# A change to a kernel

A Trainium2 kernel in Tile. Each change is traced through the code before it is run; then its result is given, and at the end why.

## The inputs

From the reference program:

~~~python
kernel_name = 'mk_decoder_postln_d1_seqx_r4_0be323'
~~~

The reference program's inputs, by name, type and shape:

~~~text
x: float32 [16, 256, 256]
ctx_1024: float32 [16, 256, 256]
L0_attn_A: float32 [256]
L0_attn_B: float32 [256, 256]
L0_attn_W: float32 [256, 256]
L0_attn_b: float32 [256]
L0_xattn_Wq: float32 [256, 256]
L0_xattn_bq: float32 [256]
L0_xattn_Wk: float32 [256, 256]
L0_xattn_bk: float32 [256]
L0_xattn_Wv: float32 [256, 256]
L0_xattn_bv: float32 [256]
L0_xattn_Wo: float32 [256, 256]
L0_xattn_bo: float32 [256]
L0_ffn_router_w1: float32 [256, 128]
L0_ffn_router_w2: float32 [128, 16]
L0_ffn_w1: float32 [16, 256, 512]
L0_ffn_w2: float32 [16, 256, 512]
L0_ffn_w3: float32 [16, 512, 256]
~~~

## The kernel

This version passes the check below. Parts that the changes do not touch are left out, as marked.

~~~python
from contextlib import ExitStack
import concourse.bass as bass
import concourse.tile as tile
from concourse import mybir
from concourse.masks import make_identity
from concourse._compat import with_exitstack
F32 = mybir.dt.float32
F32R = mybir.dt.float32r
I32 = mybir.dt.int32
U32 = mybir.dt.uint32
AF = mybir.ActivationFunctionType
ALU = mybir.AluOpType
AX = mybir.AxisListType
PSUM = bass.MemoryType.PSUM
DRAM = bass.MemoryType.DRAM
P = 128
B, S, D = 16, 256, 256
H, DK = 16, 16
WINDOW = 50
E, DFF, RH = 16, 512, 128
CAP = 64
HALF = P // E
PAIRS = B // 2
EPS = 1e-5
# ... lines 25 to 34 stand in the diff
    while live:
        for g in list(live):
            try:
                next(g)
            except StopIteration:
                live.remove(g)
def chain(*gens):
    for g in gens:
        yield from g
@with_exitstack
def decoder_layer(ctx: ExitStack, tc: tile.TileContext, a: dict, out: bass.AP):
    nc = tc.nc
    const = ctx.enter_context(tc.tile_pool(name="const", bufs=1))
    small = ctx.enter_context(tc.tile_pool(name="small", bufs=4))
    dram = ctx.enter_context(tc.tile_pool(name="dram", bufs=1, space=DRAM))
    keep = ctx.enter_context(tc.tile_pool(name="keep", bufs=1))
    ps_m = ctx.enter_context(tc.tile_pool(name="ps_m", bufs=2, space=PSUM))
# ... lines 52 to 57 stand in the diff
    ident = const.tile([P, P], F32, name="ident")
    make_identity(nc, ident)
    identr = const.tile([P, P], F32R, name="identr")
    dve.tensor_copy(identr, ident)
    neghalf = const.tile([P, 4], F32, name="neghalf")
    pool.memset(neghalf, -0.5)
    mask = const.tile([P, 164], F32, name="mask")
    pool.memset(mask, 0.0)
    for half in range(2):
        rows = mask[64 * half : 64 * half + 64]
        for sign in (1, -1):
            pool.affine_select(
                out=rows, in_=rows, pattern=[[sign, 164]], compare_op=ALU.is_ge,
# ... lines 71 to 76 stand in the diff
    idx_g = const.tile([P, E, PAIRS], I32, name="idx_g")
    wgt = const.tile([P, E, PAIRS], F32, name="wgt")
    x2d = [dram.tile([2 * S, D], F32, name=f"x2d_{j}") for j in range(PAIRS)]
    accd = [dram.tile([2 * S, D], F32, name=f"accd_{j}") for j in range(PAIRS)]
    def layernorm(dst, y, n, name, last=False):
        st = small.tile([P, n, 6], F32, tag="st", name=f"st_{name}")
        mv = small.tile([P, n, 2], F32, tag="mv", name=f"mv_{name}")
        for c in range(n):
            dve.bn_stats(st[:, c, :], y[:, c, :])
            dve.bn_aggr(mv[:, c, :], st[:, c, :])
        ve = small.tile([P, n], F32, tag="ve", name=f"ve_{name}")
        pool.tensor_scalar(ve, mv[:, :, 1], EPS, None, ALU.add)
        rstd = small.tile([P, n], F32, tag="rstd", name=f"rstd_{name}")
        pool.tensor_tensor(rstd, ve, neghalf[:, :n], ALU.pow)
        if last:
            shift = small.tile([P, n], F32, tag="shift", name=f"shift_{name}")
            dve.scalar_tensor_tensor(shift, mv[:, :, 0], -1.0, rstd, ALU.mult, ALU.mult)
        for c in range(n):
            if last:
                act.activation(
                    dst[:, c, :], y[:, c, :], AF.Identity, bias=shift[:, c : c + 1],
                    scale=rstd[:, c : c + 1],
                )
            else:
                dve.tensor_scalar(
                    dst[:, c, :], y[:, c, :], mv[:, c, 0:1], rstd[:, c : c + 1],
# ... lines 103 to 127 stand in the diff
        rope = wf.tile([P, 2, 2, DK], F32, name="rope")
        WoT = wa.tile([P, 2, 2, D], F32R, name="WoT")
# ... lines 130 to 152 stand in the diff
            for c in range(2):
                for n, src in enumerate((kS[b % 2], qS[b % 2])):
                    nc.tensor.transpose(
                        ps[:, n, c * P : (c + 1) * P],
                        src[:, c, 2 * i : 2 * i + 2].rearrange("p h t d -> p (h t d)"), identr,
# ... lines 158 to 274 stand in the diff
                for c in range(2):
                    nc.tensor.transpose(
# ... lines 277 to 282 stand in the diff
            for c in range(2):
                dve.bn_stats(st[:, c, :], y[:, c, :])
                dve.bn_aggr(mv[:, c, :], st[:, c, :])
            return mv
        def deviation(mv, name):
            ve = small.tile([P, 2], F32, tag="ve", name=f"ve_{name}")
            pool.tensor_scalar(ve, mv[:, :, 1], EPS, None, ALU.add)
            rstd = small.tile([P, 2], F32, tag="rstd", name=f"rstd_{name}")
            pool.tensor_tensor(rstd, ve, neghalf[:, :2], ALU.pow)
            return rstd
        def centred(dst, y, mv, rstd):
            for c in range(2):
                dve.tensor_scalar(
# ... lines 296 to 302 stand in the diff
            hf = DK // 2
            nv, t1v, t2v = (t.rearrange("p c (h d) -> p c h d", d=DK) for t in (n, t1, t2))
            cos = rope[:, :, 0, :].unsqueeze(2).to_broadcast([P, 2, H, DK])
            sin = rope[:, :, 1, :].unsqueeze(2).to_broadcast([P, 2, H, DK])
            eng.tensor_tensor(t1v, nv, cos, ALU.mult)
            yield
# ... lines 309 to 468 stand in the diff
            else:
# ... lines 470 to 476 stand in the diff
            idx = keep.tile([P, CAP], U32, tag="idx", name=f"idx_{half}")
            cur = lg
            for r in range(CAP // 8):
                at = slice(8 * r, 8 * r + 8)
                dve.max(out=top[:, at], in_=cur)
                dve.max_index(out=idx[:, at], in_max=top[:, at], in_values=cur)
                if r < CAP // 8 - 1:
                    rest = keep.tile([P, S], F32, tag="rest", name=f"rest_{half}_{r}", bufs=2)
                    dve.match_replace(
                        out=rest, in_to_replace=top[:, at], in_values=cur, imm_value=LOWEST
                    )
                    cur = rest
                step += 1
                yield step, LATE
            nm = small.tile([P, 1], F32, tag="rm", name=f"rm_{half}")
            dve.tensor_scalar(nm, top[:, 0:1], -1.0, None, ALU.mult)
            ex = keep.tile([P, S], F32, tag="rest", name=f"ex_{half}", bufs=2)
            total = small.tile([P, 1], F32, tag="rt", name=f"rt_{half}")
            act.activation(ex, lg, AF.Exp, bias=nm, accum_out=total)
            pt = keep.tile([P, CAP], F32, tag="pt", name=f"pt_{half}")
            act.activation(pt, top, AF.Exp, bias=nm)
            yield step + 1, LATE
            rt = small.tile([P, 1], F32, tag="rr", name=f"rr_{half}")
            dve.reciprocal(rt, total)
            dve.tensor_scalar(pt, pt, rt, None, ALU.mult)
            sm = small.tile([P, 1], F32, tag="rs", name=f"rs_{half}")
            dve.tensor_reduce(sm, pt, AX.X, ALU.add)
            dve.tensor_scalar(sm, sm, 1e-9, None, ALU.add)
            rs = small.tile([P, 1], F32, tag="ri", name=f"ri_{half}")
            dve.reciprocal(rs, sm)
            yield step + 2, LATE
            twice = keep.tile([P, 2, 2, CAP], F32, tag="twice", name=f"twice_{half}")
            for i in range(2):
                dve.tensor_copy(twice[:, 0, i, :], idx)
# ... lines 511 to 523 stand in the diff
                        dst[rows, :, js].rearrange("p e j -> p j e"), ps[rows, :, i, :],
# ... lines 525 to 591 stand in the diff
                self.gen, self.start = gen, start
                self.at = next(gen)
            def go(self, step, slot):
                while self.at == (step - self.start, slot):
                    now, self.at = self.at, next(self.gen, None)
                    if self.at is None:
# ... lines 598 to 609 stand in the diff
        def slot(step, n):
# ... lines 611 to 633 stand in the diff
    gat = ctx.enter_context(tc.tile_pool(name="gat", bufs=4))
    wpools = [ctx.enter_context(tc.tile_pool(name=f"experts{i}", bufs=1)) for i in range(3)]
    big = ctx.enter_context(tc.tile_pool(name="big", bufs=2))
    mid = ctx.enter_context(tc.tile_pool(name="mid", bufs=3))
    ps_g = ctx.enter_context(tc.tile_pool(name="ps_g", bufs=2, space=PSUM))
    ps_x = ctx.enter_context(tc.tile_pool(name="ps_x", bufs=2, space=PSUM))
    raw_of, matrices, gathered = {}, {}, {}
    def load_expert(e):
        if e >= E:
            return
        r1 = raws.tile([P, 2, DFF], F32, tag="r1", name=f"r1_{e}")
        r2 = raws.tile([P, 2, DFF], F32, tag="r2", name=f"r2_{e}")
        r3 = raws.tile([P, 4, D], F32, tag="r3", name=f"r3_{e}")
# ... lines 647 to 650 left out
    def split_expert(e):
        if e >= E:
            return
        ws = []
        for i, r in enumerate(raw_of.pop(e)):
            w = wpools[e % 3].tile([P, 2] + list(r.shape[1:]), F32R, tag=f"w{i}", name=f"w{i}_{e}")
            ws.append(w)
            for k in range(2):
                n = r.shape[1] // 2
                at = slice(k * n, (k + 1) * n)
                split(w[:, 0, at], w[:, 1, at], r[:, at], act, dve)
                yield
        matrices[e] = ws
        load_expert(e + 2)
    def gather(e, j0, nj):
        xT = big.tile([P, 2, 2, nj * P], F32R, tag="xT", name=f"xT_{e}_{j0}")
        for h in range(nj // 2):
            ps = ps_x.tile([P, 2, 2 * P], F32, tag="x", name=f"ptr_{e}_{j0}_{h}")
            for n in range(2):
                j = j0 + 2 * h + n
                xg = gat.tile([P, D], F32, tag="xg", name=f"xg_{e}_{j}")
                pool.indirect_dma_start(
                    out=xg, out_offset=None, in_=x2d[j][:, :],
                    in_offset=bass.IndirectOffsetOnAxis(ap=idx_g[:, e, j : j + 1], axis=0),
                )
                for k in range(2):
                    nc.tensor.transpose(
                        ps[:, k, n * P : (n + 1) * P], xg[:, k * P : (k + 1) * P], ident
                    )
            at = slice(2 * h * P, 2 * (h + 1) * P)
            split(xT[:, 0, :, at], xT[:, 1, :, at], ps)
            yield
        gathered[e, j0] = xT
    def outputs(e, j0, nj, w3, hT):
        for h in range(nj // 2):
            py = ps_m.tile([P, 2, D], F32, tag="m", name=f"py_{e}_{j0}_{h}")
            for n in range(2):
                at = (2 * h + n) * P
                i = 0
                for f in range(4):
                    for l, r in PASSES:
                        nc.tensor.matmul(
                            py[:, n, :], hT[:, l, f, at : at + P], w3[:, r, f, :],
# ... lines 694 to 696 left out
            for n in range(2):
                j = j0 + 2 * h + n
                y = mid.tile([P, D], F32, tag="y", name=f"y_{e}_{j}", bufs=4)
                act.activation(y, py[:, n, :], AF.Copy, scale=wgt[:, e, j : j + 1])
                pool.indirect_dma_start(
                    out=accd[j][:, :],
                    out_offset=bass.IndirectOffsetOnAxis(ap=idx_g[:, e, j : j + 1], axis=0),
                    in_=y, in_offset=None, compute_op=ALU.add,
# ... lines 705 to 709 left out
    def hidden(e, j0, nj):
        xT = gathered.pop((e, j0))
        w1, w2, w3 = matrices[e]
        cols = nj * P
        hT = big.tile([P, 2, 4, cols], F32R, tag="hT", name=f"eh_{e}_{j0}")
        for f in range(4):
            pair = []
            for w, tag in ((w1, "g"), (w2, "u")):
                ps = ps_g.tile([P, cols], F32, tag=tag, name=f"p{tag}_{e}_{j0}_{f}")
                i = 0
                for k in range(2):
                    for l, r in PASSES:
                        nc.tensor.matmul(
                            ps, w[:, l, k, f * P : (f + 1) * P], xT[:, r, k, :],
# ... lines 724 to 726 left out
                pair.append(ps)
            gate = mid.tile([P, cols], F32, tag="gate", name=f"gate_{e}_{j0}_{f}")
            act.activation(gate, pair[0], AF.Silu)
            h = mid.tile([P, cols], F32, tag="h", name=f"h_{e}_{j0}_{f}")
            dve.tensor_tensor(h, gate, pair[1], ALU.mult)
            split(hT[:, 0, f, :], hT[:, 1, f, :], h)
            yield
            if f == 1 and waiting:
                yield from waiting.pop()
        waiting.append(outputs(e, j0, nj, w3, hT))
    def finish(j):
        x3 = mid.tile([P, 4, D], F32, tag="x3", name=f"x3_{j}", bufs=4)
# ... lines 739 to 750 left out
    for n, unit in enumerate(units):
        side = []
        if n + 1 < len(units):
            side.append(gather(*units[n + 1]))
        if n == 0:
            side += [split_expert(1), routing]
        elif n % 2 and splits:
            side.append(splits.pop(0))
        run(hidden(*unit), *side)
    run(*waiting)
def _rope():
    import numpy as np
    freq = 1.0 / 10000.0 ** (np.arange(0, DK, 2, dtype=np.float32) / np.float32(DK))
    ang = np.arange(S, dtype=np.float32)[:, None] * freq.astype(np.float32)[None, :]
# ... lines 765 to 768 left out
def kernel(**inputs):
# ... lines 770 to 772 left out
    def plain(name):
        return np.ascontiguousarray(inputs[name])
    def turned(name):
        return np.ascontiguousarray(np.swapaxes(np.asarray(inputs[name]), -1, -2))
    host = {
        "x": plain("x"),
        "xT": turned("x"),
        "ctxT": turned("ctx_1024"),
        "A": plain("L0_attn_A"),
        "BT": turned("L0_attn_B"),
# ... lines 783 to 811 left out
~~~

## The check

Each version is built for the chip and then run in the instruction-level simulator with its race detector on. The run must end, and the outputs must be finite and agree with the reference within bounds. A version can fail by a data race, a semaphore race, a deadlock, NaN or inf, wrong values, a read of memory that it has not written, or a refusal by the build. The simulator fills memory that was never written with NaN and refuses most reads of bytes that still belong to an earlier tile. Tile gives a tile its slot at its first write; tiles of one tag take their slots in the order in which the code first writes them, while other ready work may be reordered; a deadlock over slots is found when the kernel is built.

## Change 1, to the kernel above

~~~diff
--- before.py
+++ after.py
@@ -25,10 +25,8 @@
 MASKED = -float(2 ** 30)
 LOWEST = -3.0e38
 HIGHEST = 3.0e38
-AHEAD = 3
+LAG = 6
 KEYS = ((0, 114), (14, 178), (78, 242), (142, 256))
-PCOL = (0, 128 + 14, 384 + 78, 640 + 14)
-PAD = 768
 PASSES = ((0, 0), (0, 1), (1, 0))
 def run(*gens):
     live = list(gens)
@@ -52,6 +50,8 @@
     act, dve, pool = nc.scalar, nc.vector, nc.gpsimd
     def copy(eng, dst, src):
         (eng.copy if eng is act else eng.tensor_copy)(dst, src)
+    def remainder(dst, src):
+        dve.tensor_tensor(dst[:, 1], src, dst[:, 0].bitcast(F32), ALU.subtract)
     def split(hi, lo, src, hi_eng=act, lo_eng=dve):
         copy(hi_eng, hi, src)
         lo_eng.tensor_tensor(lo, src, hi.bitcast(F32), ALU.subtract)
@@ -71,6 +71,7 @@
                 fill=MASKED, base=WINDOW - sign * 50, channel_multiplier=-sign,
             )
     masks = (mask[:, 50:164], mask[:, 0:164], mask[:, 0:164], mask[:, 0:114])
+    maskT = const.tile([P, 2, 192], F32R, name="maskT")
     second = const.tile([P, 1], F32, name="second")
     pool.memset(second[:CAP], 0.0)
     pool.memset(second[CAP:], float(S))
@@ -103,25 +104,24 @@
                     ALU.subtract, ALU.mult,
                 )
     with ExitStack() as actx:
-        io = actx.enter_context(tc.tile_pool(name="io", bufs=2))
-        scr = actx.enter_context(tc.tile_pool(name="scr", bufs=2))
+        io = actx.enter_context(tc.tile_pool(name="io", bufs=1))
+        scr = actx.enter_context(tc.tile_pool(name="scr", bufs=1))
         wf = actx.enter_context(tc.tile_pool(name="wf", bufs=1))
         wa = actx.enter_context(tc.tile_pool(name="wa", bufs=1))
         ring = actx.enter_context(tc.tile_pool(name="ring", bufs=2))
-        ps_s = actx.enter_context(tc.tile_pool(name="ps_s", bufs=2, space=PSUM))
-        ps_t = actx.enter_context(tc.tile_pool(name="ps_t", bufs=2, space=PSUM))
         ps_h = actx.enter_context(tc.tile_pool(name="ps_h", bufs=1, space=PSUM))
-        ps_o = actx.enter_context(tc.tile_pool(name="ps_o", bufs=1, space=PSUM))
+        ps_s = actx.enter_context(tc.tile_pool(name="ps_s", bufs=1, space=PSUM))
+        ps_x = actx.enter_context(tc.tile_pool(name="ps_x", bufs=2, space=PSUM))
+        ps_o = actx.enter_context(tc.tile_pool(name="ps_o", bufs=2, space=PSUM))
         def tiles(where, shape, dt, n, name):
             return [where.tile(shape, dt, name=f"{name}{i}") for i in range(n)]
-        def zero(t):
-            pool.memset(t.bitcast(F32) if t.dtype == F32R else t, 0.0)
+        def fill(t, eng=pool, value=0.0):
+            eng.memset(t.bitcast(F32) if t.dtype == F32R else t, value)
         def both(t):
             return t.to_broadcast([P, 2, D])
-        BT, WT, WkT, WvT = (
-            wf.tile([P, 2, D], F32, name=f"w_{n}") for n in ("BT", "WT", "WkT", "WvT")
+        BT, WT, WkT, WvT, WqT = (
+            wf.tile([P, 2, 2, D], F32R, name=f"w_{n}") for n in ("BT", "WT", "WkT", "WvT", "WqT")
         )
-        WqT = wf.tile([P, 2, 2, D], F32R, name="w_WqT")
         b_s5, bk, bq, bo = (wf.tile([P, 1, D], F32, name=n) for n in ("b_s5", "bk", "bq", "bo"))
         ab = wf.tile([P, 2], F32, name="ab")
         abc = wf.tile([P, 2, S], F32, name="abc")
@@ -130,23 +130,29 @@
         rw1 = keep.tile([P, 2, 2, RH], F32R, name="rw1")
         rw2 = keep.tile([P, 2 * P - E], F32, name="rw2")
         v_ring = tiles(wa, [P, 2, H, 2 * DK], F32, 3, "v")
-        q_ring = tiles(wa, [P, 4, 2, 64], F32R, AHEAD + 2, "qb")
-        p_ring = tiles(wa, [P, PAD], F32, 3, "p")
+        ones = wa.tile([P, 2, 2 * DK], F32, name="ones")
+        k_ring = tiles(wa, [P, 4, S], F32R, 3, "kh")
+        q_ring = tiles(wa, [P, 4, 4, 2, 64], F32R, 3, "qh")
         qS, kS = (tiles(wa, [P, 2, H, 4, DK], F32R, 2, n) for n in ("qS", "kS"))
-        loaded, ready, placed, attended, logits = {}, {}, {}, {}, {}
-        turned, score_ps, prob_ps, probs, sums = {}, {}, {}, {}, {}
+        plain = scr.tile([P, 2, 192], F32, tag="kn", name="plain_mask")
+        pool.memset(plain, 0.0)
+        for c in range(2):
+            for sign in (1, -1):
+                pool.affine_select(
+                    out=plain[:, c], in_=plain[:, c], pattern=[[sign, 192]],
+                    compare_op=ALU.is_ge, fill=MASKED, base=WINDOW - sign * 64 * c,
+                    channel_multiplier=-sign,
+                )
+        dve.tensor_copy(maskT, plain)
+        ready, attended, logits = {}, {}, {}
+        turned, row_ps, maxima_of, col_ps, probs, po_of = {}, {}, {}, {}, {}, {}
         def rows_of(name):
             return a[name].rearrange("(k p) n -> p k n", p=P)
-        def load(b):
-            if b >= B:
-                return
-            xt, xT, ct = (
-                io.tile([P, 2, D], F32, tag=n, name=f"{n}_{b}") for n in ("xt", "xT", "ct")
-            )
-            nc.sync.dma_start(xT, a["xT"][b].rearrange("(k p) s -> p k s", p=P))
-            nc.sync.dma_start(xt, a["x"][b].rearrange("(c p) d -> p c d", p=P))
-            nc.sync.dma_start(ct, a["ctxT"][b].rearrange("(k p) s -> p k s", p=P))
-            loaded[b] = (xt, xT, ct)
+        def load(name, b):
+            t = io.tile([P, 2, D], F32, tag=name, name=f"{name}_{b}")
+            src = a[name][b]
+            nc.sync.dma_start(t, src.rearrange("(k p) n -> p k n", p=P))
+            return t
         def heads(t):
             b, i = divmod(t, 8)
             ps = ps_h.tile([P, 2, S], F32R, tag="h", name=f"qk_{b}_{i}")
@@ -158,117 +164,118 @@
                     )
             turned[t] = ps
         def heads_out(t):
+            n, j = divmod(t, 4)
+            ps = turned.pop(t)
+            act.copy(k_ring[n % 3][:, j], ps[:, 0])
+            for h in range(2):
+                rows = slice(64 * h, 64 * h + 64)
+                act.copy(
+                    q_ring[n % 3][rows, j, :, h, :],
+                    ps[rows, 1].rearrange("p (w q) -> p w q", w=4),
+                )
+        def scores(t, s):
             b, i = divmod(t, 8)
-            ps = turned.pop(t)
-            kq = ring.tile([P, 2, S], F32R, tag="kq", name=f"kq_{b}_{i}", bufs=AHEAD + 2)
-            copy(dve if i % 4 == 3 else act, kq, ps)
-            qT = q_ring[t % len(q_ring)]
-            for hd in range(2):
-                rows = slice(64 * hd, 64 * hd + 64)
-                nc.sync.dma_start(
-                    qT[rows, :, hd, :].bitcast(F32),
-                    kq[rows, 1].bitcast(F32).rearrange("p (w q) -> p w q", w=4),
-                )
-            placed[t] = (qT, kq)
-        def scores(t):
+            n, j = divmod(t, 4)
+            sc = ps_s.tile([P, 2, 164], F32, tag="s", name=f"sc_{b}_{i}_{s}")
+            for w in (2 * s, 2 * s + 1):
+                k0, k1 = KEYS[w]
+                row_ps[t, w] = sc[:, w % 2, : k1 - k0]
+                nc.tensor.matmul(
+                    row_ps[t, w], q_ring[n % 3][:, j, w].rearrange("p h q -> p (h q)"),
+                    k_ring[n % 3][:, j, k0:k1], start=True, stop=True,
+                )
+        def maxima(t, s):
+            n, j = divmod(t, 4)
+            if n not in maxima_of:
+                maxima_of[n] = ring.tile([P, 4, 4], F32, tag="nm", name=f"nm_{n}")
+            for w in (2 * s, 2 * s + 1):
+                n_k = KEYS[w][1] - KEYS[w][0]
+                sn = ring.tile([P, 164], F32, tag="sn", name=f"sn_{t}_{w}", bufs=1)
+                dve.tensor_tensor_reduce(
+                    out=sn[:, :n_k], in0=row_ps.pop((t, w)), in1=masks[w], scale=-1.0,
+                    scalar=HIGHEST, op0=ALU.add, op1=ALU.min,
+                    accum_out=maxima_of[n][:, j, w : w + 1],
+                )
+        def maxima_rows(t):
+            n, j = divmod(t, 4)
+            if j < 3:
+                return
+            ps = ps_h.tile([16, P], F32, tag="h", name=f"nmT_{n}")
+            nc.tensor.transpose(ps, maxima_of.pop(n).rearrange("p j w -> p (j w)"), ident)
+            nr = ring.tile([16, 2, P], F32R, tag="nr", name=f"nr_{n}")
+            split(nr[:, 0], nr[:, 1], ps)
+            for h in range(2):
+                for part in range(2):
+                    at = 64 * h + 48 + part
+                    nc.sync.dma_start(
+                        q_ring[n % 3][at : at + 1, :, :, h, :].bitcast(F32),
+                        nr[:, part, 64 * h : 64 * h + 64].bitcast(F32),
+                    )
+        def columns(t):
             b, i = divmod(t, 8)
-            qT, kq = placed.pop(t)
-            for s in range(2):
-                sc = ps_s.tile([P, 2, 164], F32, tag="s", name=f"sc_{b}_{i}_{s}")
-                for j in range(2):
-                    w = 2 * s + j
-                    k0, k1 = KEYS[w]
+            n, j = divmod(t, 4)
+            pair = [
+                ps_x.tile([P, 2, 192], F32, tag="x", name=f"st_{b}_{i}_{h}") for h in range(2)
+            ]
+            for ps in pair:
+                nc.tensor.matmul(
+                    ps, identr, maskT, start=True, stop=False, skip_group_check=True
+                )
+            for c in range(2):
+                for h in range(2):
+                    rows = slice(64 * h, 64 * h + 64)
                     nc.tensor.matmul(
-                        sc[:, j, : k1 - k0], qT[:, w].rearrange("p h q -> p (h q)"),
-                        kq[:, 0, k0:k1], start=True, stop=True,
+                        pair[h][:, c], k_ring[n % 3][rows, j, c * P : (c + 1) * P],
+                        q_ring[n % 3][rows, j, c : c + 3, h, :], start=False, stop=True,
+                        skip_group_check=True,
                     )
-                    score_ps[t, w] = sc[:, j, : k1 - k0]
+            col_ps[t] = pair
         def exponents(t):
             b, i = divmod(t, 8)
-            sn = ring.tile([P, 4, 164], F32, tag="sn", name=f"sn_{b}_{i}")
-            nm = small.tile([P, 4], F32, tag="nm", name=f"nm_{b}_{i}")
-            sm = small.tile([P, 4], F32, tag="sm", name=f"sm_{b}_{i}")
-            p = p_ring[t % len(p_ring)]
-            for w in range(4):
-                n = KEYS[w][1] - KEYS[w][0]
-                dve.tensor_tensor_reduce(
-                    out=sn[:, w, :n], in0=score_ps.pop((t, w)), in1=masks[w],
-                    scale=-(DK ** -0.5), scalar=HIGHEST, op0=ALU.add, op1=ALU.min,
-                    accum_out=nm[:, w : w + 1],
-                )
-                act.activation(
-                    p[:, PCOL[w] : PCOL[w] + n], sn[:, w, :n], AF.Exp,
-                    bias=nm[:, w : w + 1], scale=-1.0, accum_out=sm[:, w : w + 1],
-                )
-            probs[t] = (p, sm)
-        def normalised(t):
-            b, i = divmod(t, 8)
-            p, sm = probs[t]
-            rc = small.tile([P, 4], F32, tag="rc", name=f"rc_{b}_{i}")
-            dve.reciprocal(rc, sm)
-            for ws, n in ((slice(1, 3), 164), (slice(0, 4, 3), 114)):
-                at, step = PCOL[ws.start], (PCOL[2] - PCOL[1], PCOL[3] - PCOL[0])[n == 114]
-                pv = bass.AP(
-                    p.tensor, p.offset + at, [list(p.ap[0]), [step, 2], [1, n]]
-                )
-                pool.tensor_tensor(
-                    pv, pv, rc[:, ws].unsqueeze(2).to_broadcast([P, 2, n]), ALU.mult
-                )
-        def transpose(t):
-            b, i = divmod(t, 8)
-            p, _ = probs.pop(t)
-            prob_ps[t] = []
-            for c, blocks in ((0, (0, 1, 3)), (1, (2, 4, 5))):
-                ps = ps_t.tile([P, 3, 2, 64], F32, tag="t", name=f"pp_{b}_{i}_{c}")
-                for n, blk in enumerate(blocks):
-                    nc.tensor.transpose(
-                        ps[:, n].rearrange("p h q -> p (h q)"), p[:, blk * P : (blk + 1) * P],
-                        ident,
-                    )
-                prob_ps[t].append(ps)
-        def transpose_out(t):
-            b, i = divmod(t, 8)
-            pT = ring.tile([P, 2, 3, 2, 64], F32, tag="pT", name=f"pT_{b}_{i}", bufs=3)
-            for c, ps in enumerate(prob_ps.pop(t)):
-                copy((act, dve)[c], pT[:, c], ps)
-            probs[t, "T"] = pT
-        def values(t):
+            probs[t] = ring.tile([P, 2, 2, 192], F32, tag="pT", name=f"pT_{b}_{i}", bufs=3)
+            for h, ps in enumerate(col_ps.pop(t)):
+                act.activation(probs[t][:, h], ps, AF.Exp, scale=DK ** -0.5)
+        def weighed(t, c, n):
             b, i = divmod(t, 8)
             g, j = divmod(i, 4)
-            pT = probs.pop((t, "T"))
-            v = v_ring[b % 3]
-            if j == 0:
-                sums[b, g] = ps_o.tile([P, S], F32, tag="o", name=f"po_{b}_{g}")
-            po = sums[b, g]
-            for c in range(2):
-                for hd in range(2):
-                    at = 64 * hd + 32 * (j // 2)
-                    nc.tensor.matmul(
-                        po[at : at + 32, 64 * c : 64 * c + 192], v[:, c, 2 * i + hd, :],
-                        pT[:, c, :, hd, :], start=(j % 2 == 0 and c == 0),
-                        stop=(j % 2 == 1 and c == 1), skip_group_check=True,
-                    )
+            if (b, g) not in po_of:
+                po_of[b, g] = ps_o.tile([P, 2, S], F32, tag="o", name=f"po_{b}_{g}")
+            for h in range(2):
+                at = 64 * h + 32 * (j % 2)
+                w = ones[:, j // 2] if n else v_ring[b % 3][:, c, 2 * i + h, :]
+                nc.tensor.matmul(
+                    po_of[b, g][at : at + 32, n, 64 * c : 64 * c + 192], w,
+                    probs[t][:, h, c, :], start=(j < 2 and c == 0 and n == 0),
+                    stop=(j >= 2 and c == 1), skip_group_check=True,
+                )
         def values_out(t):
             b, i = divmod(t, 8)
-            if i % 4 == 3:
-                oT = ring.tile([P, 2, S], F32R, tag="oT", name=f"oT_{b}_{i // 4}")
-                split(oT[:, 0], oT[:, 1], sums.pop((b, i // 4)))
-                attended.setdefault(b, []).append(oT)
-        def project(lhsT, w, name):
-            ps = ps_m.tile([P, 2, D], F32, tag="m", name=f"ps_{name}")
-            for c in range(2):
-                for k in range(2):
-                    nc.tensor.matmul(
-                        ps[:, c, :], lhsT[:, k, c * P : (c + 1) * P], w[:, k, :],
-                        start=(k == 0), stop=(k == 1),
-                    )
-            return ps
-        def project3(ps, lhsTs, ws):
+            g, j = divmod(i, 4)
+            if j < 3:
+                return
+            po = po_of.pop((b, g))
+            rc = ring.tile([P, S], F32, tag="rc", name=f"rc_{b}_{g}", bufs=1)
+            dve.reciprocal(rc, po[:, 1])
+            o = ring.tile([P, S], F32, tag="o", name=f"o_{b}_{g}", bufs=1)
+            dve.tensor_tensor(o, po[:, 0], rc, ALU.mult)
+            oT = ring.tile([P, 2, S], F32R, tag="oT", name=f"oT_{b}_{g}", bufs=3)
+            split(oT[:, 0], oT[:, 1], o, act, pool)
+            attended.setdefault(b, []).append(oT)
+        def project(ps, lhsTs, ws):
             n, last = 0, len(lhsTs) * len(PASSES) - 1
             for lhsT, w in zip(lhsTs, ws, strict=True):
                 for l, r in PASSES:
                     nc.tensor.matmul(ps, lhsT(l), w(r), start=(n == 0), stop=(n == last))
                     n += 1
+        def projected(src, w, name):
+            ps = ps_m.tile([P, 2, D], F32, tag="m", name=f"ps_{name}")
+            for c in range(2):
+                project(
+                    ps[:, c, :],
+                    [lambda l, k=k: src[:, l, k, c * P : (c + 1) * P] for k in range(2)],
+                    [lambda r, k=k: w[:, r, k, :] for k in range(2)],
+                )
+            return ps
         def transposed(src, name):
             ps = ps_m.tile([P, 2, S], F32, tag="m", name=f"ps_{name}")
             for k in range(2):
@@ -277,6 +284,10 @@
                         ps[:, k, c * P : (c + 1) * P], src[:, c, k * P : (k + 1) * P], ident
                     )
             return ps
+        def parts(src, tag, b, bufs=1):
+            t = scr.tile([P, 2, 2, S], F32R, tag=tag, name=f"{tag}_{b}", bufs=bufs)
+            split(t[:, 0], t[:, 1], src, act, dve if b < 1 else pool)
+            return t
         def statistics(y, name):
             st = small.tile([P, 2, 6], F32, tag="st", name=f"st_{name}")
             mv = small.tile([P, 2, 2], F32, tag="mv", name=f"mv_{name}")
@@ -296,7 +307,7 @@
                     dst[:, c, :], y[:, c, :], mv[:, c, 0:1], rstd[:, c : c + 1],
                     ALU.subtract, ALU.mult,
                 )
-        def rotation(n, r, eng, name):
+        def rotation(n, eng, name):
             t1, t2 = (
                 scr.tile([P, 2, D], F32, tag="t", name=f"t{i}_{name}", bufs=4) for i in (1, 2)
             )
@@ -309,160 +320,158 @@
             eng.tensor_tensor(t2v[:, :, :, :hf], nv[:, :, :, hf:], sin[:, :, :, :hf], ALU.mult)
             eng.tensor_tensor(t2v[:, :, :, hf:], nv[:, :, :, :hf], sin[:, :, :, hf:], ALU.mult)
             yield
-            eng.tensor_tensor(r, t1, t2, ALU.add)
-            yield
-        def parts_of(dst, src, high, rest):
-            sv = src.rearrange("p c (h d) -> p c h d", d=DK)
+            eng.tensor_tensor(t1, t1, t2, ALU.add)
+            yield t1v
+        def score_parts(dst, sv, high, rest, eng):
             for c in range(2):
                 act.copy(dst[:, c, :, high, :], sv[:, c].unsqueeze(2).to_broadcast([P, H, 2, DK]))
             yield
-            (dve if rest == 2 else pool).tensor_tensor(
+            eng.tensor_tensor(
                 dst[:, :, :, rest, :], sv, dst[:, :, :, 0, :].bitcast(F32), ALU.subtract
             )
             yield
         def front(b):
-            yield -3, LATE
-            if b > 0:
-                load(b)
-            yield 0, TENSOR
-            xt, xT, ct = loaded[b]
+            eng = dve if b < 1 else pool
+            yield -2, LATE
+            xT = load("xT", b)
+            yield 0, LATE
+            xr = parts(xT, "xr", b)
+            yield 2, TENSOR
             pu = ps_m.tile([P, 2, S], F32, tag="m", name=f"pu_{b}")
             for n in range(2):
-                for k in range(2):
-                    nc.tensor.matmul(
-                        pu[:, n, :], BT[:, k, n * P : (n + 1) * P], xT[:, k, :],
-                        start=(k == 0), stop=(k == 1),
-                    )
-            yield 0, LATE
-            xb = scr.tile([P, 2, D], F32, tag="xb", name=f"xb_{b}")
-            pool.tensor_tensor(xb, xt, both(b_s5), ALU.add)
-            yield 1, FIRST
+                project(
+                    pu[:, n, :],
+                    [lambda l, k=k: BT[:, l, k, n * P : (n + 1) * P] for k in range(2)],
+                    [lambda r, k=k: xr[:, r, k, :] for k in range(2)],
+                )
+            yield 3, LATE
+            xt = load("x", b)
             hT = scr.tile([P, 2, S], F32, tag="hT", name=f"hT_{b}")
             for n in range(2):
                 dve.tensor_tensor_scan(
                     hT[:, n, :], abc[:, n, :], pu[:, n, :], 0.0, ALU.mult, ALU.add
                 )
-            yield 2, TENSOR
-            py = project(hT, WT, f"y_{b}")
-            yield 3, FIRST
-            x1 = scr.tile([P, 2, D], F32, tag="y", name=f"y_{b}")
+            yield 4, LATE
+            hr = parts(hT, "hr", b)
+            yield 5, LATE
+            xb = scr.tile([P, 2, D], F32, tag="xb", name=f"xb_{b}")
+            pool.tensor_tensor(xb, xt, both(b_s5), ALU.add)
+            yield 6, TENSOR
+            py = projected(hr, WT, f"y_{b}")
+            yield 7, FIRST
+            x1 = scr.tile([P, 2, D], F32, tag="y", name=f"y_{b}", bufs=2)
             dve.tensor_tensor(x1, py, xb, ALU.add)
-            yield 3, LATE
+            yield 7, LATE
             mv = statistics(x1, f"a{b}")
-            yield 4, LATE
+            yield 8, LATE
             rstd = deviation(mv, f"a{b}")
-            yield 5, LATE
+            yield 9, LATE
             centred(x1, x1, mv, rstd)
-            yield 6, TENSOR
+            yield 10, TENSOR
             ps = transposed(x1, f"x1T_{b}")
-            yield 6, LATE
-            x1b = ring.tile([P, 2, D], F32, tag="x1b", name=f"x1b_{b}", bufs=4)
+            yield 11, FIRST
+            x1T = scr.tile([P, 2, 2, S], F32R, tag="x1T", name=f"x1T_{b}")
+            act.copy(x1T[:, 0], ps)
+            yield 11, LATE
+            remainder(x1T, ps)
+            yield 13, TENSOR
+            pq = projected(x1T, WqT, f"q_{b}")
+            yield 14, FIRST
+            qn = scr.tile([P, 2, D], F32, tag="qn", name=f"qn_{b}")
+            dve.tensor_tensor(qn, pq, both(bq), ALU.add)
+            yield 15, LATE
+            rot = rotation(qn, eng, f"q_{b}")
+            next(rot)
+            yield 16, LATE
+            next(rot)
+            yield 17, LATE
+            qr = next(rot)
+            yield 18, LATE
+            x1b = ring.tile([P, 2, D], F32, tag="x1b", name=f"x1b_{b}", bufs=3)
             pool.tensor_tensor(x1b, x1, both(bo), ALU.add)
             ready[b] = x1b
-            yield 7, FIRST
-            x1T = scr.tile([P, 2, 2, S], F32R, tag="x1T", name=f"x1T_{b}", bufs=1)
-            split(x1T[:, 0], x1T[:, 1], ps)
-            yield 9, TENSOR
-            pq = ps_m.tile([P, 2, D], F32, tag="m", name=f"pq_{b}")
-            for c in range(2):
-                project3(
-                    pq[:, c, :],
-                    [lambda l, k=k: x1T[:, l, k, c * P : (c + 1) * P] for k in range(2)],
-                    [lambda r, k=k: WqT[:, r, k, :] for k in range(2)],
-                )
-            yield 10, FIRST
-            qn = scr.tile([P, 2, D], F32, tag="n", name=f"qn_{b}")
-            dve.tensor_tensor(qn, pq, both(bq), ALU.add)
-            yield 11, LATE
-            qr = scr.tile([P, 2, D], F32, tag="qr", name=f"qr_{b}", bufs=1)
-            rot = rotation(qn, qr, dve if b == 0 else pool, f"q_{b}")
-            next(rot)
-            next(rot)
-            yield 12, LATE
-            next(rot)
-            yield 13, LATE
-            out = parts_of(qS[b % 2], qr, slice(0, 2), 2)
+            out = score_parts(qS[b % 2], qr, slice(0, 2), 2, eng)
             next(out)
-            yield 14, LATE
+            yield 19, LATE
             next(out)
         def front_context(b):
-            yield 3, TENSOR
-            xt, xT, ct = loaded.pop(b)
-            pk = project(ct, WkT, f"k_{b}")
-            yield 4, FIRST
-            kn = scr.tile([P, 2, D], F32, tag="n", name=f"kn_{b}")
+            eng = dve if b < 1 else pool
+            yield 3, LATE
+            ct = load("ctxT", b)
+            yield 5, LATE
+            cr = parts(ct, "cr", b, 2)
+            yield 7, TENSOR
+            pk = projected(cr, WkT, f"k_{b}")
+            yield 8, FIRST
+            kn = scr.tile([P, 2, D], F32, tag="kn", name=f"kn_{b}")
             dve.tensor_tensor(kn, pk, both(bk), ALU.add)
-            yield 5, TENSOR
-            pv = project(ct, WvT, f"v_{b}")
-            yield 5, LATE
-            kr = scr.tile([P, 2, D], F32, tag="kr", name=f"kr_{b}", bufs=1)
-            rot = rotation(kn, kr, dve if b == 0 else pool, f"k_{b}")
+            yield 13, LATE
+            rot = rotation(kn, eng, f"k_{b}")
             next(rot)
-            yield 6, FIRST
-            v = v_ring[b % 3]
-            for pos in range(2):
-                for c in range(2):
-                    dst = v[:, c].rearrange("p (j s h) d -> p j s h d", s=2, h=2)
-                    src = pv[:, c].rearrange("p (j s h d) -> p j s h d", s=2, h=2, d=DK)
-                    copy(
-                        (act, dve)[pos], dst[:, :, pos, :, pos * DK : pos * DK + DK],
-                        src[:, :, pos],
-                    )
-            yield 6, LATE
+            yield 14, LATE
             next(rot)
-            yield 7, LATE
-            next(rot)
-            yield 8, LATE
-            out = parts_of(kS[b % 2], kr, slice(0, 3, 2), 1)
+            yield 15, LATE
+            kr = next(rot)
+            yield 16, LATE
+            out = score_parts(kS[b % 2], kr, slice(0, 3, 2), 1, eng)
             next(out)
-            yield 9, LATE
+            yield 17, TENSOR
+            pv = projected(cr, WvT, f"v_{b}")
+            yield 17, LATE
             next(out)
+            yield 18, FIRST
+            v = v_ring[b % 3].rearrange("p c (g s r) d -> p (c g) s r d", g=2, s=2)
+            src = pv.rearrange("p c (g s r d) -> p (c g) s r d", g=2, s=2, d=DK)
+            for s in range(2):
+                act.copy(v[:, :, s, :, s * DK : s * DK + DK], src[:, :, s])
         def back(b):
-            yield 12, TENSOR
+            yield 18, TENSOR
             outs, x1b = attended.pop(b), ready.pop(b)
             pz = ps_m.tile([P, 2, D], F32, tag="m", name=f"pz_{b}")
             for c in range(2):
-                project3(
+                project(
                     pz[:, c, :],
                     [lambda l, g=g: outs[g][:, l, c * P : (c + 1) * P] for g in range(2)],
                     [lambda r, g=g: WoT[:, r, g, :] for g in range(2)],
                 )
-            yield 13, FIRST
+            yield 19, FIRST
             x2 = keep.tile([P, 2, D], F32, tag="x2", name=f"x2_{b}", bufs=2)
             dve.tensor_tensor(x2, pz, x1b, ALU.add)
-            yield 13, LATE
+            yield 19, LATE
             mv = statistics(x2, f"b{b}")
-            yield 14, LATE
+            yield 20, LATE
             rstd = deviation(mv, f"b{b}")
-            yield 15, LATE
+            yield 21, LATE
             centred(x2, x2, mv, rstd)
-            yield 16, TENSOR
+            yield 22, TENSOR
             ps = transposed(x2, f"x2T_{b}")
-            yield 16, LATE
+            yield 22, LATE
             rows = slice((b % 2) * S, (b % 2 + 1) * S)
             for dst in (x2d, accd):
                 nc.sync.dma_start(dst[b // 2][rows, :].rearrange("(c p) d -> p c d", p=P), x2)
-            yield 17, FIRST
+            yield 23, FIRST
             x2T = keep.tile([P, 2, 2, S], F32R, tag="x2T", name=f"x2T_{b}")
-            split(x2T[:, 0], x2T[:, 1], ps)
-            yield 18, TENSOR
+            act.copy(x2T[:, 0], ps)
+            yield 23, LATE
+            remainder(x2T, ps)
+            yield 24, TENSOR
             pr = ps_m.tile([P, S], F32, tag="m", name=f"pr_{b}")
-            project3(
+            project(
                 pr, [lambda l, k=k: rw1[:, l, k, :] for k in range(2)],
                 [lambda r, k=k: x2T[:, r, k, :] for k in range(2)],
             )
-            yield 19, FIRST
+            yield 25, FIRST
             th = keep.tile([P, S], F32, tag="th", name=f"th_{b}")
             act.activation(th, pr, AF.Tanh, scale=0.5)
-            yield 19, LATE
+            yield 25, LATE
             rh = keep.tile([P, S], F32, tag="rh", name=f"rh_{b}")
             dve.scalar_tensor_tensor(rh, th, 1.0, pr, ALU.add, ALU.mult)
-            yield 21, TENSOR
+            yield 27, TENSOR
             i = b % HALF
             at = P - E - E * i
             pl = ps_m.tile([P, S], F32, tag="m", name=f"pl_{b}")
             nc.tensor.matmul(pl, rw2[:, at : at + P], rh, start=True, stop=True)
-            yield 22, FIRST
+            yield 28, FIRST
             if i == 0:
                 logits[b // HALF] = keep.tile([P, S], F32, tag="lg", name=f"lg_{b}", bufs=2)
                 dve.tensor_scalar(logits[b // HALF], pl, 0.5, None, ALU.mult)
@@ -470,7 +479,7 @@
                 lg = logits[b // HALF]
                 dve.scalar_tensor_tensor(lg, pl, 0.5, lg, ALU.mult, ALU.add)
         def route(half):
-            step = 23
+            step = 29
             yield step, LATE
             lg = logits.pop(half)
             top = keep.tile([P, CAP], F32, tag="top", name=f"top_{half}")
@@ -511,13 +520,13 @@
                 dve.tensor_scalar(twice[:, 1, i, :], pt, rs, None, ALU.mult)
             js = slice(half * HALF // 2, (half + 1) * HALF // 2)
             for n, dst in ((0, idx_g), (1, wgt)):
-                yield step + 3 + 2 * n, TENSOR
+                yield step + 5 + 4 * n, TENSOR
                 ps = ps_m.tile([P, HALF // 2, 2, E], F32, tag="m", name=f"pi_{half}_{n}")
                 nc.tensor.transpose(
                     ps.rearrange("p j i e -> p (j i e)"),
                     twice[:, n].rearrange("p i c -> p (i c)"), ident,
                 )
-                yield step + 4 + 2 * n, FIRST
+                yield step + 6 + 4 * n, FIRST
                 for i in range(2):
                     rows = slice(CAP * i, CAP * i + CAP)
                     dve.tensor_scalar(
@@ -525,67 +534,72 @@
                         second[rows] if n == 0 else 0.0, None, ALU.add,
                     )
         def prepare():
-            yield 0, FIRST
-            xt, xT, ct = (
-                io.tile([P, 2, D], F32, tag=n, name=f"{n}_0") for n in ("xt", "xT", "ct")
-            )
-            nc.sync.dma_start(xT, a["xT"][0].rearrange("(k p) s -> p k s", p=P))
-            nc.scalar.dma_start(BT, rows_of("BT"))
+            yield -2, LATE
+            def raw(name, queue, like=None):
+                t = scr.tile([P, 2, RH if name == "rw1" else D], F32, tag="t",
+                             name=f"raw_{name}", bufs=4)
+                queue.dma_start(t, rows_of(name))
+                return t
+            raw_B = raw("BT", nc.scalar)
             nc.scalar.dma_start(ab, a["A"].rearrange("(k p) -> p k", p=P))
-            nc.sync.dma_start(xt, a["x"][0].rearrange("(c p) d -> p c d", p=P))
-            nc.scalar.dma_start(WT, rows_of("WT"))
-            nc.sync.dma_start(b_s5[:, 0, :], a["b"].partition_broadcast(P))
-            nc.sync.dma_start(ct, a["ctxT"][0].rearrange("(k p) s -> p k s", p=P))
-            loaded[0] = (xt, xT, ct)
-            nc.scalar.dma_start(WkT, rows_of("WkT"))
-            load(1)
-            dve.tensor_copy(abc, ab.unsqueeze(2).to_broadcast([P, 2, S]))
+            raw_W = raw("WT", nc.scalar)
+            nc.scalar.dma_start(b_s5[:, 0, :], a["b"].partition_broadcast(P))
+            raw_k = raw("WkT", nc.scalar)
             nc.scalar.dma_start(bk[:, 0, :], a["bk"].partition_broadcast(P))
             nc.scalar.dma_start(rope, a["rope"].rearrange("(c p) t d -> p c t d", p=P))
-            raw_q = scr.tile([P, 2, D], F32, tag="t", name="raw_q", bufs=4)
-            nc.sync.dma_start(raw_q, rows_of("WqT"))
-            nc.scalar.dma_start(WvT, rows_of("WvT"))
+            dve.tensor_copy(abc, ab.unsqueeze(2).to_broadcast([P, 2, S]))
+            split(BT[:, 0], BT[:, 1], raw_B)
+            yield 1, LATE
+            raw_q = raw("WqT", nc.sync)
             nc.scalar.dma_start(bq[:, 0, :], a["bq"].partition_broadcast(P))
+            split(WT[:, 0], WT[:, 1], raw_W)
+            yield 2, LATE
+            raw_v = raw("WvT", nc.sync)
+            split(WkT[:, 0], WkT[:, 1], raw_k)
+            fill(q_ring[0])
+            yield 3, LATE
             nc.scalar.dma_start(bo[:, 0, :], a["bo"].partition_broadcast(P))
             bvT = small.tile([P, 2], F32, tag="bvT", name="bvT", bufs=1)
             nc.scalar.dma_start(bvT, a["bv"].rearrange("(k p) -> p k", p=P))
-            raw_o = scr.tile([P, 2, D], F32, tag="t", name="raw_o", bufs=4)
-            nc.sync.dma_start(raw_o, rows_of("WoT"))
+            raw_o = raw("WoT", nc.sync)
+            split(WqT[:, 0], WqT[:, 1], raw_q)
+            for t in qS:
+                fill(t[:, :, :, 3, :])
+            for t in kS:
+                fill(t[:, :, :, 3, :], value=1.0)
+            yield 4, LATE
             raw_t = scr.tile([P, 2, D], F32, tag="t", name="raw_t", bufs=4)
-            src = a["WoT"].rearrange("(g j hd d) n -> j hd d g n", g=2, j=4, hd=2)
+            src = a["WoT"].rearrange("(g s r hd d) n -> r s hd d g n", g=2, s=2, r=2, hd=2)
             for hd in range(2):
-                for j in range(4):
-                    at = 64 * hd + 16 * j
-                    nc.sync.dma_start(raw_t[at : at + 16], src[j, hd])
-            raw_r = scr.tile([P, 2, RH], F32, tag="t", name="raw_r", bufs=4)
-            nc.sync.dma_start(raw_r, rows_of("rw1"))
-            yield 1, LATE
-            zero(q_ring[0])
-            zero(q_ring[1])
-            yield 2, LATE
-            split(WqT[:, 0], WqT[:, 1], raw_q)
-            for t in qS + kS:
-                zero(t[:, :, :, 3, :])
-            bvb = scr.tile([P, 2, P], F32, tag="n", name="bvb")
+                for r in range(2):
+                    for s in range(2):
+                        at = 64 * hd + 32 * r + 16 * s
+                        nc.sync.dma_start(raw_t[at : at + 16], src[r, s, hd])
+            split(WvT[:, 0], WvT[:, 1], raw_v)
+            fill(q_ring[1])
+            yield 5, LATE
+            raw_r = raw("rw1", nc.sync)
+            bvb = scr.tile([P, 2, P], F32, tag="qn", name="bvb")
             dve.tensor_copy(bvb, bvT.unsqueeze(2).to_broadcast([P, 2, P]))
-            yield 3, TENSOR
+            yield 6, TENSOR
             pb = ps_m.tile([P, D], F32, tag="m", name="pb")
             for k in range(2):
                 nc.tensor.matmul(pb, bvb[:, k, :], raw_o[:, k, :], start=(k == 0), stop=(k == 1))
-            yield 4, FIRST
+            yield 7, FIRST
             dve.tensor_tensor(bo[:, 0, :], pb, bo[:, 0, :], ALU.add)
-            yield 4, LATE
-            for t in v_ring[:2] + p_ring[:1]:
-                zero(t)
-            dve.memset(rw2, 0.0)
+            yield 7, LATE
+            for t in v_ring:
+                fill(t)
+            fill(ones)
+            for s in range(2):
+                fill(ones[:, s, s * DK : s * DK + DK], value=1.0)
+            fill(rw2)
             nc.sync.dma_start(rw2[:, P - E : P], a["rw2"])
-            yield 7, LATE
-            for t in q_ring[2:] + p_ring[1:]:
-                zero(t)
+            fill(q_ring[2])
+            yield 8, LATE
             split(WoT[:, 0], WoT[:, 1], raw_t)
-            yield 8, LATE
+            yield 9, LATE
             split(rw1[:, 0], rw1[:, 1], raw_r)
-            zero(v_ring[2])
         FIRST, TENSOR, LATE = range(3)
         class Side:
             def __init__(self, gen, start):
@@ -598,12 +612,13 @@
                         return False
                     assert self.at > now
                 return True
-        start = [8 * b - 18 for b in range(B)]
-        start[1] = start[0] + 2
-        T = start[0] - 3
+        start = [8 * b - 22 for b in range(B)]
+        context_start = list(start)
+        start[1] = start[0] + 4
+        T = start[0] - 2
         sides = [Side(prepare(), start[0])]
         for b in range(B):
-            sides += [Side(front(b), start[b]), Side(front_context(b), start[b])]
+            sides += [Side(front(b), start[b]), Side(front_context(b), context_start[b])]
             sides.append(Side(back(b), 8 * b))
             if b % HALF == HALF - 1 and b < B - 1:
                 sides.append(Side(route(b // HALF), 8 * b))
@@ -611,23 +626,27 @@
             for s in list(sides):
                 if not s.go(step, n):
                     sides.remove(s)
-        def at(fn, t):
+        def at(fn, t, *args):
             if 0 <= t < 8 * B:
-                fn(t)
+                fn(t, *args)
         with tc.manual_schedule():
             while sides:
                 slot(T, FIRST)
-                at(values_out, T - 4)
-                at(normalised, T - 1)
-                at(transpose, T - 2)
-                at(values, T - 3)
+                at(values_out, T - LAG - 3)
+                at(heads_out, T + 2)
+                at(scores, T, 0)
+                at(maxima, T, 0)
+                for c in range(2):
+                    at(weighed, T - LAG - 1, c, 0)
+                    at(weighed, T - LAG - 2, c, 1)
                 slot(T, TENSOR)
-                at(heads_out, T + AHEAD - 1)
-                at(exponents, T)
-                at(transpose_out, T - 2)
+                at(scores, T, 1)
+                at(maxima, T, 1)
+                at(columns, T - LAG)
+                at(exponents, T - LAG)
                 slot(T, LATE)
-                at(heads, T + AHEAD)
-                at(scores, T + 1)
+                at(maxima_rows, T - 1)
+                at(heads, T + 3)
                 T += 1
         routing = route(1)
     raws = ctx.enter_context(tc.tile_pool(name="raws", bufs=2))
~~~

### Trace

1. Hunks, in order.
- Constants: `LAG = 6` replaces `AHEAD`, `PCOL` and `PAD`.
- `remainder`: the DVE half of `split`.
- `maskT` [P,2,192] F32R in `const`.
- Pools: `io` and `scr` go to bufs=1; PSUM becomes ps_h 1, ps_s 1, ps_x 2, ps_o 2; `fill` is new; five weights become two-part F32R.
- `ones`, `k_ring`, `q_ring` (3 each), `plain` under tag "kn"; `load` per tensor.
- Attention rewritten: `heads_out`, `scores`, `maxima`, `maxima_rows` (tag "h", `nr`, DMAs into `q_ring`), `columns`, `exponents`, `weighed`, `values_out`.
- `parts`; `rotation` now yields `t1v` (tag "t", bufs=4); `score_parts`.
- `front`, `front_context`, `back` and `route` restepped.
- `prepare`: seven raw tiles under "t", fills.
- Starts, `context_start`, main loop.

2. Do the PSUM banks fit? ps_m 2, ps_h 1 (2048 B), ps_s 1 (1312 B), ps_x 2 (1536 B each), ps_o 2 (2048 B each): 8 of 8.

3. Does SBUF fit? Per partition, KiB:
- const: 0.5+0.5+0.66+1.5+1, about 4.2.
- wf: 20+4+2+0.3 = 26.3.
- wa: WoT 4, v 12, ones 0.25, k_ring 12, q_ring 24, qS/kS 32 = 84.3.
- io: 6.
- scr: kn 2, t 8, xr 4, hr 4, cr 8, hT 2, xb 2, y 4, x1T 4, qn 2 = 40.
- ring: sn 0.7, nr 2, pT 9, rc 1, o 1, oT 6, x1b 6, nm 0.1 = 25.8.
- keep: rw1 2, rw2 1, x2 4, x2T 4, th, rh 2, lg 2, rest 2, top/idx/pt 0.75, twice 1 = 18.8; small under 2.

The total is about 207, against about 208 usable in the Trainium skill, SBUF — State Buffer. In bytes: const 512+512+16+656+1536+4+512+512 = 4260; wf 20480+4096+8+2048+256 = 26888; wa 4096+12288+256+12288+24576+32768 = 86272; io 6144; scr 40960; ring 656+2048+9216+1024+1024+6144+6144+128 = 26384; keep 2048+960+4096+4096+2048+2048+2048+768+1024 = 19136. These sum to 210044. Small, four slots each: st 96 (n=4 in `finish` if so called), mv 32, ve 16, rstd 16, shift 16, five of 4, giving 784, plus 8. The total is 210836 of about 212,800, leaving about 2,000 B before padding. With 32 B padding, about 38 small slots add under 900 B. It fits narrowly.

4. Slot order of tag "t". start[0] = -22, start[1] = -18, context_start[1] = -14. The raws are B, W, k (rel -2), q (1), v (2), o (3), t (4), r (5). raw_v, the fifth, needs raw_B, split at -2. raw_o needs raw_W (split at 1), raw_t needs raw_k (2), raw_r needs raw_q (3). All raws are last read by rel 9, absolute -13. Rotations: k0 at -9 (freed by -5), q0 at -7 (freed by -3), q1 at -3 LATE. The four slots are enough for k0 and q0 until -5; q1 at -3 and k1 at -1 take freed slots. q1 is freed at +1, k1 at +3. For b=2 (start -6): k at 7, q at 9; then k3 at 15 after k2's release at 11. Two rotations are live at most.

5. ps_m, 2 slots. Lifetimes for start s: pu s+2..s+3 LATE, py s+6..7, x1T s+10..11 LATE, pq s+13..14, pk s+7..8, pv s+17..18. Back, with 8b = s+22: pz s+40..41, x2T s+44..45 LATE, pr s+46..47 LATE, pl s+49..50. Allocation at TENSOR mod 8: pu 2, py 6, x1T 2, pq 5, pk 7, pv 1, pz 0, x2T 4, pr 6, pl 1.
- Step 1: pv, pl; pz was read at 1 FIRST, and pk at 0 FIRST.
- Step 2: pu, x1T; pv and pl were read at 2 FIRST.
- Step 4: x2T. Step 5: pq beside x2T (read until 5 LATE).
- Step 6: py, pr; both slots are free.
- Step 7: pk; py was read at 7 FIRST and pr is held.
- Step 0: pz.

Startup: pu0 -20, pb, py0 and pu1 at -16. `pb` (side order first) is read at -15 FIRST, py0 at -15 FIRST, and pu1 is a third tile. Its matmuls wait on TensorE for a slot freed by DVE adds that depend only on work issued earlier (PE, GpSimd and DMA), so the question is DVE order. At -16 LATE no DVE instruction depends on pu1; its scan is at -15 LATE, behind both adds. Other engines at -16 LATE: front_context(0) and front(0) issue nothing, and prepare goes from 6 TENSOR to 7 FIRST. The PE work behind pu1 (pk0 at -15) then needs the second freed slot, which the same adds release. This is a stall, with no cycle.

Route(0), with `step` 37 after eight rounds: TENSOR at 42 and 46 relative to 56, absolute 98 and 102, relative to s phases (s ≡ 2 mod 8) 0 and 4. Those phases hold one allocation each: pz, and x2T. At phase 0, pk was freed at FIRST and pr at 7 LATE. At phase 4 both slots are free; pq at 5 follows the route read at 5 FIRST.

6. io and scr with one slot. xT1 is loaded at -20, after `parts` at -22. xr1 is written at -18 LATE, after pu0 at -20. hT1 at -15 follows hr0 at -18; hr1 at -14 follows py0. xb1 at -13 follows -15. "kn": `plain` is consumed at once. "qn": bvb is read at -16, qn0 runs -8..-6, qn1 starts at -4. kn0 runs -14..-8 and kn1 starts at -6. x1b, bufs=3: written at s+18, read at s+41, a span of 23 against a reuse distance of 24. For b=0..3 the writes are at -4, 0, 12, 20 and the first release at 19, which precedes 20.

7. qS/kS timing. heads(t) runs at T=t-3 LATE, so batch b spans 8b-3..8b+4. front's last write is s+19 = 8b-3 LATE, in `slot(T, LATE)` before `heads`. Batch b+2 writes kS at 8b+10. For b=1, qS[1] is written at 0..1, unshared. v_ring is written at 8b-4 and read until 8b+14; it is reused at 8b+20.

8. q_ring and k_ring. Group n: heads_out at T=4n-2..4n+1; columns at 4n+6..4n+9; group n+3 overwrites slot j at 4n+10+j. maxima_rows(4n+3) runs at T=4n+4, before columns. heads_out rewrites rows 48..63 with qS part 3, zero, so stale maxima vanish before `scores`. The off-diagonal blocks stay at the fills (-20, -18, -15). Tag "h": at LATE the nmT tile follows qk(T+2), read earlier in step T, and `heads` follows the split. No cycle.

9. Maxima arithmetic. kS part 3 is 1.0 and rows 48, 49 of q hold hi and lo of -max, so columns yields s - max. The source [16, 64] in order (j w), q matches the destination [1, j, w, q]; both are DMAs over tracked tiles. Any shift cancels in the normalisation.

10. maskT. For c, key k = 128c+p and query 64c+x. Sign 1: 50-64c-p+x ≥ 0, which is q-k+50 = x-64c-p+50. Sign -1: 50+64c+p-x. Both match. Chunk 0 covers queries 0..191 (needed to 177); chunk 1 covers 64..255 (needed from 78).

11. PSUM written-bits, per the Trainium skill, PSUM — Partial Sum Buffer: a start clears the bank on the written quadrants, and a cleared bit means overwrite. Quadrants 2h + j%2. Step order per T and c: weighed(T-7,c,0), weighed(T-8,c,1). j=0 starts its quadrants at c=0, n=0; its n=1 comes a step later into cleared columns. j=1 starts different quadrants. j=2, 3 accumulate, with v and `ones` zero outside half s. c=1 adds on 64..191 and overwrites 192..255. In `columns` the mask matmul (384 columns) starts each bank. The h=0 and h=1 row tiles write separate tiles, and the preceding mask matmul is full-row.

12. Layout. Head 8g+4s+2r+hd lands at row 64hd+32r+16s; j = 2s+r; this matches `raw_t`. pT lives from t+6 to t+8 with bufs=3, and pT(t+3) is written at t+9. values_out at t+9 follows the last weighing at t+8. oT bufs=3: b,g0 at 8b+12, g1 at 8b+16, read at 8b+18; the fourth comes at 8b+24. GpSimd operands (`o`, `parts` sources, qn, kn) are all SBUF.

13. No certain fault was found. The riskiest accesses are the row DMAs into `q_ring`, closed by `at(maxima_rows, T - 1)` preceding `columns`, and the shared po bank, closed by `start=(j < 2 and c == 0 and n == 0)`. Residual risks are the 2 KiB SBUF margin, then the three-tile ps_m stall at -16. The forecast is a pass.

Verdict before the run: it passes the check (chance of passing: 62 in 100).

### Result

The version passed the check.

## Why change 1 passed

A near version failed with a data race:

~~~text
PsumBankConflict: PSUM bank conflict (core 0): PE WRITE(st_0_0_0_802) and the earlier PE WRITE(st_0_0_0_802) both use PSUM bank 4, partitions 0-31, and nothing orders them: the earlier instruction is PE instruction #247 and engine PE is only synchronized with PE instructions through #239. PSUM collision: two Tensor Engine matmuls from different row tiles (stationary operands at SBUF partitions 0 and 64, tiling mode 64x128) write the same PSUM bank quadrant (partitions 0-127 and 0-127) without ordering. The PE array runs different row tiles of one tiling mode concurrently; on trn2 this is NRT error 1004 (PSUM_COLLISION) at 4 or more fp32 columns per matmul and silently wrong sums at 1-2 colum [cut]
~~~

From that version to this one (the hunks that bear on the fault; 2 others are left out):

~~~diff
--- before.py
+++ after.py
@@ -212,25 +212,28 @@
                         nr[:, part, 64 * h : 64 * h + 64].bitcast(F32),
                     )
-        def columns(t, c):
+        def columns(t):
             b, i = divmod(t, 8)
             n, j = divmod(t, 4)
-            ps = ps_x.tile([P, 2, 192], F32, tag="x", name=f"st_{b}_{i}_{c}")
-            nc.tensor.matmul(
-                ps, identr, maskT[:, c : c + 1].to_broadcast([P, 2, 192]),
-                start=True, stop=False, skip_group_check=True,
-            )
-            for h in range(2):
-                rows = slice(64 * h, 64 * h + 64)
+            pair = [
+                ps_x.tile([P, 2, 192], F32, tag="x", name=f"st_{b}_{i}_{h}") for h in range(2)
+            ]
+            for ps in pair:
                 nc.tensor.matmul(
-                    ps[:, h], k_ring[n % 3][rows, j, c * P : (c + 1) * P],
-                    q_ring[n % 3][rows, j, c : c + 3, h, :], start=False, stop=True,
-                    skip_group_check=True,
-                )
-            col_ps[t, c] = ps
-        def exponents(t, c):
+                    ps, identr, maskT, start=True, stop=False, skip_group_check=True
+                )
+            for c in range(2):
+                for h in range(2):
+                    rows = slice(64 * h, 64 * h + 64)
+                    nc.tensor.matmul(
+                        pair[h][:, c], k_ring[n % 3][rows, j, c * P : (c + 1) * P],
+                        q_ring[n % 3][rows, j, c : c + 3, h, :], start=False, stop=True,
+                        skip_group_check=True,
+                    )
+            col_ps[t] = pair
+        def exponents(t):
             b, i = divmod(t, 8)
-            if c == 0:
-                probs[t] = ring.tile([P, 2, 2, 192], F32, tag="pT", name=f"pT_{b}_{i}", bufs=3)
-            act.activation(probs[t][:, c], col_ps.pop((t, c)), AF.Exp, scale=DK ** -0.5)
+            probs[t] = ring.tile([P, 2, 2, 192], F32, tag="pT", name=f"pT_{b}_{i}", bufs=3)
+            for h, ps in enumerate(col_ps.pop(t)):
+                act.activation(probs[t][:, h], ps, AF.Exp, scale=DK ** -0.5)
         def weighed(t, c, n):
             b, i = divmod(t, 8)
~~~

The weakest place is `columns`. Its score matmuls take `rows = slice(64 * h, 64 * h + 64)` as the stationary operand, so h=0 and h=1 are different row tiles, and both write all 128 partitions.

The rule stands in the message and in the Trainium skill, PSUM — Partial Sum Buffer, and the two agree: TensorE writes from different row tiles of one tiling mode must not share a bank quadrant without ordering. The error comes at 4 or more fp32 columns; these matmuls write 192.

The near version allocated one tile per chunk `c`, of 2 × 192 × 4 = 1536 B, inside one bank, and wrote `ps[:, h]` from both heads. The message names that tile, `st_0_0_0`, in bank 4, with stationary operands at partitions 0 and 64 in mode 64x128. The two instructions are likely the h=0 and h=1 matmuls of c=0. Disjoint columns did not protect them.

This version allocates `pair` with one tile per `h` and writes `pair[h][:, c]`. The two score matmuls into a bank now come from the same row tile, and the two heads sit in the two `ps_x` slots. The mask matmul into each bank uses all 128 rows of `identr`; the simulator accepted it beside the 64-row writes, and on the chip that was not run.

The trace in hindsight. The forecast was right. Step 11 decided it: "The h=0 and h=1 row tiles write separate tiles". Step 13 left that access out of its riskiest ones, though the near version failed there.

Step 1 is false in "seven raw tiles": seven come from `raw` and `raw_t` is the eighth; step 4 lists all eight. It is also false in "five weights become two-part F32R": the removed line shows that `WqT` already had that form, so four weights become it.

Step 3 rested on a guess, n=4 in the left-out lines of `finish`, and on a guessed padding; its sum of 210836 B recounts. The result settles both open doubts: SBUF fits, and the third `ps_m` tile at -16 gives no deadlock.

To carry over. When a change splits matmuls into row tiles by slicing the stationary operand at partitions 0 and 64, check which index selects the PSUM tile. Row tiles of one tiling mode that nothing orders must not share a bank quadrant: here each needs its own bank, because disjoint columns of one bank quadrant still collide.
